# A change to a kernel

A Trainium2 kernel in raw Bass. Each change is traced through the code before it is run; then its result is given, and at the end why.

## The inputs

From the reference program:

~~~python
kernel_name = 'mk_xattn_ffn_d2_seqx_r2_54a787'
~~~

The reference program's inputs, by name, type and shape:

~~~text
x: float32 [2, 2048, 512]
ctx_1024: float32 [2, 128, 512]
itok_BxS_0_511: int32 [2, 2048]
L0_xattn_Wq: float32 [512, 512]
L0_xattn_Wkv: float32 [1024, 512]
L0_xattn_Wo: float32 [512, 512]
L0_ffn_rhs: float32 [512, 512]
L1_xattn_in_proj_weight: float32 [1536, 512]
L1_xattn_in_proj_bias: float32 [1536]
L1_xattn_out_w: float32 [512, 512]
L1_xattn_out_b: float32 [512]
L1_ffn_w_switch: float32 [512, 8]
L1_ffn_b_switch: float32 [8]
L1_ffn_w1: float32 [8, 512, 2048]
L1_ffn_b1: float32 [8, 2048]
L1_ffn_w2: float32 [8, 2048, 512]
L1_ffn_b2: float32 [8, 512]
~~~

## The kernel

This version passes the check below. Parts that the changes do not touch are left out, as marked.

~~~python
import numpy as np
import concourse.bass as bass
from concourse import mybir
from contextlib import ExitStack
P = 128
B, S, D = 2, 2048, 512
T = B * S
KEYS = 128
H, HD = 16, 32
KC = D // P
HPC = H // KC
SUP = 512
NSUB = SUP // P
NSUP = T // SUP
# ... lines 15 to 32 left out
def build(nc, x, ctxT, segT, seg, wq0, wkv0, wo0, rhs, wqkv1, bq1, bk1, bv1, wo1, bo1,
# ... lines 34 to 45 left out
    with ctx:
# ... lines 47 to 78 left out
        xs0 = sb("xs0", [P, NSUB, ROW], fp32)
# ... lines 80 to 139 left out
        LAST = NS - 1
        def raw_of(s, m):
            if s == LAST and m >= KC // 2:
                return c_raw_last[:, m - KC // 2, :]
            return c_raw[:, (KC * s + m) % RING, :]
        def c_of(s):
            return (c_full, cT_hi, cT_lo) if s < LAST else (c_full_last, qT_lo, qT_hi)
        def xn_of(s):
            return probs if s == LAST - 1 else xn
        def xs_of(s):
            return xs0 if s < NSUP or (s - NSUP) % 2 else xs1
        attn.close()
        moe = ExitStack()
        ctx.enter_context(moe)
        def mb(name, shape, dt):
            return moe.enter_context(nc.sbuf_tensor(name, shape, dt))
        NR = NU
        w1_raw = mb("w1_raw", [P, NR, KC, UF], fp32)
        w2_raw = mb("w2_raw", [P, NR, UC, D], fp32)
        w2_hi, w2_lo = mb("w2_hi", [P, 2, UC, D], f32r), mb("w2_lo", [P, 2, UC, D], f32r)
        tT_hi, tT_lo = mb("tT_hi", [P, KC, CAP], f32r), mb("tT_lo", [P, KC, CAP], f32r)
        hid = mb("hid", [P, 2, UC, CAP], fp32)
        h_hi, h_lo = mb("h_hi", [P, 2, UC, CAP], f32r), mb("h_lo", [P, 2, UC, CAP], f32r)
        w1_hi, w1_lo = mb("w1_hi", [P, 2, KC, UF], f32r), mb("w1_lo", [P, 2, KC, UF], f32r)
        tok = mb("tok", [P, RT, ROW], fp32)
        tokn = mb("tokn", [P, RT, D], fp32)
        b2_sb = mb("b2_sb", [P, D], fp32)
        y_sb = mb("y_sb", [P, RT, D], fp32)
        e_moments = mb("e_moments", [P, RT, 6], fp32)
        e_mean_var = mb("e_mean_var", [P, RT, 2], fp32)
        e_var_eps = mb("e_var_eps", [P, RT], fp32)
        e_rstd = mb("e_rstd", [P, RT], fp32)
        tok_id = mb("tok_id", [P, RT], u32)
        banks = [ctx.enter_context(nc.psum_tensor(f"bank{i}", [P, 512], fp32)) for i in range(8)]
# ... lines 174 to 180 stand in the diff
            return (o_bank, pv_bank if s < LAST - 2 else q_bank)[j % 2]
        def log_bank(s):
            return q_bank if s in (LAST - 2, LAST) else pv_bank
        def counts(s):
            return log_bank(s)[:, 2 * NSUB * E:(3 * NSUB + 1) * E]
        z_bank = (pv_bank, o_bank)
        f_bank = (st_bank[0], st_bank[1], q_bank, o_bank)
        def r_bank(m, j):
            return (st_bank[j], (st_bank[2], st_bank[3], pv_bank, q_bank)[j])[m == KC - 1]
        ld_w = {n: sem("ld_" + n) for n in
                ("ctx", "wk0", "wv0", "wk1", "wv1", "wq0", "wo0", "wq1", "wo1", "rhs", "small", "bv", "bo")}
        consts_ready, pool_step, dve_step = sem("consts_ready"), sem("pool_step"), sem("dve_step")
        bias_scaled, dve_consts, met = sem("bias_scaled"), sem("dve_consts"), sem("met")
        k_done, k_hi_done, k_lo_done, krow_done = sem("k_done"), sem("k_hi_done"), sem("k_lo_done"), sem("krow_done")
        v_done, v_evac = sem("v_done"), sem("v_evac")
        wq_hi_done, wq_done, wo_hi_done, wo_done = (sem("wq_hi_done"), sem("wq_done"),
                                                    sem("wo_hi_done"), sem("wo_done"))
        zrow_done, slot_zero = sem("zrow_done"), sem("slot_zero")
        rhs_amax, rhs_T, rhs_col, rhs_row, rhs_evac, rhs_done = (
            sem("rhs_amax"), sem("rhs_T"), sem("rhs_col"), sem("rhs_row"), sem("rhs_evac"), sem("rhs_done"))
        xa_load = [sem(f"xa_load{j}") for j in range(NSUB)]
        xb_load = [sem(f"xb_load{j}") for j in range(NSUB)]
        seg_load, seg_clamped, seg_step = sem("seg_load"), sem("seg_clamped"), sem("seg_step")
        sets_done, ln_col, sets_ready = sem("sets_done"), sem("ln_col"), sem("sets_ready")
        x_stats, x_aggr, x_var, x_rstd, x_shift, xn_done = (sem("x_stats"), sem("x_aggr"), sem("x_var"),
                                                            sem("x_rstd"), sem("x_shift"), sem("xn_done"))
        xT_done, xT_hi_done, xT_lo_done = sem("xT_done"), sem("xT_hi_done"), sem("xT_lo_done")
        q_done, q_hi_done, q_lo_done = sem("q_done"), sem("q_hi_done"), sem("q_lo_done")
        r_done, max_done, m_done, aux_done = sem("r_done"), sem("max_done"), sem("m_done"), sem("aux_done")
        st_done, exp_done = sem("st_done"), sem("exp_done")
        pv_done, craw_done, sum_done = sem("pv_done"), sem("craw_done"), sem("sum_done")
        inv_done, inv_store, invb_load = sem("inv_done"), sem("inv_store"), sem("invb_load")
        c_mul, c_hi_done, c_lo_done = sem("c_mul"), sem("c_hi_done"), sem("c_lo_done")
        o_done, res_done, xb_biased = sem("o_done"), sem("res_done"), sem("xb_biased")
# ... lines 215 to 221 left out
        r_step, r_negtop, r_exp, r_hot, r_cum, r_place, r_slot, r_plain = (
            sem("r_step"), sem("r_negtop"), sem("r_exp"), sem("r_hot"), sem("r_cum"), sem("r_place"),
            sem("r_slot"), sem("r_plain"))
        plain_store, plain_late, slot_store = sem("plain_store"), sem("plain_late"), sem("slot_store")
# ... lines 226 to 252 left out
        def wait(e, s, v):
            if not isinstance(v, int) or v > 0:
                e.wait_ge(s, v)
# ... lines 256 to 266 left out
        def _(sp):
# ... lines 268 to 320 left out
            def inverse_rows(s):
                sp.wait_ge(inv_done, 2 * (s + 1))
                load(inv_dram[s % 2, :, :].rearrange("g (m n) -> (g m) n", m=KC), inv[0:P:8, :], inv_store)
                sp.wait_ge(inv_store, 16 * (s + 1))
                if s < LAST:
                    wait(sp, o_done, NSUB * s)
                else:
                    sp.wait_ge(st_done, HPC * KC * NS)
                for g in range(HPC):
                    load(c_of(s)[0][head(g), :, :].rearrange("p m n -> p (m n)"),
                         inv_dram[s % 2, g:g + 1, :].to_broadcast([HD, KC * SUP]), invb_load)
            def bias_rows(s, j):
                sp.wait_ge(res_done, NSUB * (s - 1) + j + 1)
                load_x(s, j, xb, xb_load)
            def plain_rows(s, j):
                n = NSUB * (s - NSUP) + j
                sp.wait_ge(r_plain, n + 1)
                load(out_tiles[n, :, :], xn_of(s)[:, j, :], plain_store if s < LAST - 1 else plain_late)
            for i in range(-2, NS - 1):
# ... lines 340 to 350 left out
                if i == 0:
                    sp.wait_ge(wo_done, 1)
                    load(w_stage, chunked(rhs), ld_w["rhs"])
                if i == 3:
                    sp.wait_ge(rhs_done, KC)
                    load(w_stage, chunked(wqkv1[:, 0:D]), ld_w["wq1"])
                if i == 7:
                    sp.wait_ge(wq_done, 2)
                    load(w_stage, chunked(wo1), ld_w["wo1"])
                    sp.wait_ge(slot_zero, 16 * E * RT)
                    load(bo_sb, bo1.to_broadcast([P, D]), ld_w["bo"])
                if real(O):
                    inverse_rows(O)
                if i == 1:
                    sp.wait_ge(v_done, 2 * B)
                    for j in range(NSUB):
                        load_x(0, j, xb, xb_load)
                if real(TT):
                    bias_rows(O, NSUB - 1)
                    for j in range(NSUB):
                        n = NSUB * TT + j
                        if layer(TT) == 0:
                            sp.wait_ge(x2_done, n + 1)
                            load(x2_tiles[n, :, :], xs0[:, j, 0:D], x2_store[j])
                        else:
                            plain_rows(TT, j)
                if real(O):
                    for j in range(NSUB - 1):
                        bias_rows(O + 1, j)
                if 2 <= i < 6:
                    sp.wait_ge(zrow_done, 1)
                    for n in range(NSUB * (i - 2), NSUB * (i - 1)):
# ... lines 383 to 395 stand in the diff
                    sp.wait_ge(c_mul, KC * NS)
                w1_load(0, u)
            for j in range(NSUB):
                plain_rows(LAST - 1, j)
            sp.wait_ge(st_done, HPC * KC * NS)
            for u in range(NU):
                w2_load(0, u)
            for j in range(NSUB):
                plain_rows(LAST, j)
            sp.wait_ge(slot_store, SLOTS_ALL)
            sp.wait_ge(plain_store, PLAIN_ALL)
            sp.wait_ge(plain_late, LATE_ALL)
            rows_load(0)
            expert(0, True, units=False)
            with sp.Fori(1, E - 1) as e:
                expert(e, True)
            expert(E - 1, False)
        @block.gpsimd
        def _(pool):
            g_ = nc.gpsimd
            steps = [0]
            def step(ins):
                steps[0] += 1
                ins.then_inc(pool_step, 1)
                pool.wait_ge(pool_step, steps[0])
            def sets(s):
                pool.wait_ge(seg_load, 16 * (s + 1))
                pool.wait_ge(sets_ready, 1)
                g_.tensor_scalar(seg_f[:, :], seg_row[:, :], 0.0, float(KEYS - 1 + LOOKBACK),
                                 ALU.max, ALU.min).then_inc(seg_clamped, 1)
                pool.wait_ge(seg_clamped, s + 1)
                g_.tensor_scalar(seg_f[:, :], seg_f[:, :], set_add[:, 0:1], set_inv[:, 0:1],
# ... lines 428 to 512 left out
            def scatter_rows(s):
                wait_apart(pool, r_slot, s - NSUP + 1)
                if s == NSUP:
                    pool.wait_ge(slot_zero, 16 * E * RT)
                for j in range(NSUB):
                    pool.indirect_dma_start(
                        slots_dram, bass.IndirectOffsetOnAxis(ap=slot[:, j:j + 1], axis=0),
                        xs_of(s)[:, j, :], None, bounds_check=E * CAP - 1, oob_is_err=False).then_inc(slot_store, 16)
            for i in range(-2, NS - 1):
                F, X, O, TT = i + 1, i + 2, i - 1, i - 2
                mid = real(i)
                int8_tail = real(TT) and layer(TT) == 0
                if i == -2:
                    continue
                if real(TT):
                    tail_root(TT, 1)
                if real(O) and layer(O) == 1:
                    for j in range(NSUB):
                        bias_xb(O, j)
                if int8_tail:
                    add_residual(TT, 0)
                    add_residual(TT, 1)
                if real(X) and X > 0:
                    x_root(X)
                if int8_tail:
                    add_residual(TT, 2)
                    add_residual(TT, 3)
                if real(F) and layer(F) == 0:
                    ln_columns(F)
                if F == NSUP:
                    pool.wait_ge(m_done, NSUP)
                    g_.memset(negm[:, :, :, KC:KC + 2], 0.0).then_inc(ln_col, 1)
                if real(TT) and layer(TT) == 1:
                    scatter_rows(TT)
                if 0 <= X < NSUP and X > 0:
                    sets(X)
                if real(O):
                    tail_root(O, 0)
# ... lines 551 to 561 stand in the diff
            tail_root(LAST, 1)
            scatter_rows(LAST - 1)
            scatter_rows(LAST)
            def roots(e):
                inverse_root(e_var_eps[:, :], e_mean_var[:, :, 1], e_rstd[:, :], e_aggr, RT * (e + 1),
                             e_rstd_step, e + 1, e_rstd_done)
            def scatter(e):
                for r in range(RT):
                    wait_apart(pool, e_yout, RT * e + r + 1)
                    pool.indirect_dma_start(
                        out, bass.IndirectOffsetOnAxis(ap=tok_id[:, r:r + 1], axis=0),
                        y_sb[:, r, :], None, bounds_check=T - 1, oob_is_err=False).then_inc(y_store, 16)
            roots(0)
            pool.wait_ge(plain_store, PLAIN_ALL)
            pool.wait_ge(plain_late, LATE_ALL)
            with pool.Fori(0, E - 1) as e:
                roots(e + 1)
                scatter(e)
            scatter(E - 1)
            pool.wait_ge(y_store, 16 * E * RT)
        @block.scalar
        def _(act):
            a = nc.scalar
            def k_high(L, m):
                act.wait_ge(k_done, KC * L + m + 1)
                src = (st_bank[2], st_bank[3], pv_bank, o_bank)[m] if L == 0 else o_bank
                src = src[:, 0:B * KEYS].rearrange("p (b n) -> p b n", b=B)
                if L == 0:
                    a.activation(kT_hi[:, L, :, m, :], src, ACT.Copy).then_inc(k_hi_done, 1)
                else:
                    a.activation(kT_hi[:, L, :, m, :], src, ACT.Identity, bias=bk_sb[:, m:m + 1]).then_inc(k_hi_done, 1)
            def k_rows(s):
# ... lines 594 to 599 left out
            def exps(s, m):
                for g in range(HPC):
# ... lines 602 to 604 left out
                    a.activation(probs[:, g, :], st_bank[g][:, :], ACT.Exp).then_inc(exp_done, 1)
# ... lines 606 to 623 left out
            def c_high(s, m):
                act.wait_ge(c_mul, KC * s + m + 1)
                if s < LAST:
                    wait(act, o_done, NSUB * s)
                else:
                    act.wait_ge(st_done, HPC * KC * NS)
                full, hi, lo = c_of(s)
                a.activation(hi[:, m, :], full[:, m, :], ACT.Copy).then_inc(c_hi_done, 1)
# ... lines 632 to 636 left out
            def x_high(s, j):
                act.wait_ge(xT_done, NSUB * s + j + 1)
                wait(act, q_done, KC * s)
                a.activation(xT_hi[:, :, cols128(j)],
                             st_bank[X_BANK[j]][:, :].rearrange("p (k t) -> p k t", k=KC),
                             ACT.Copy).then_inc(xT_hi_done, 1)
            def aux_copy(s):
                act.wait_ge(m_done, s + 1)
                wait(act, st_done, HPC * KC * s)
                a.activation(aux[:, :], st_bank[3][:, :], ACT.Copy).then_inc(aux_done, 1)
# ... lines 647 to 708 left out
            for i in range(-2, NS - 1):
# ... lines 710 to 712 left out
                if i > -2:
# ... lines 714 to 749 left out
                    if oo:
                        for m in range(KC):
                            c_high(O, m)
# ... lines 753 to 765 left out
                    if mid:
                        c_copy(i, 2)
                    if mid:
                        exps(i, 3)
                    if fr:
                        q_high(F, 3)
                    if i == NSUP - 2:
                        wq_high(1)
                    if i == 0:
                        k_high(1, 3)
                if xx:
                    x_high(X, 0)
                    x_high(X, 1)
                if i > -2 and oo:
                    tail_norm(O, 0)
                    tail_norm(O, 1)
                if xx:
                    x_high(X, 2)
                    x_high(X, 3)
                if mid:
                    c_copy(i, 3)
                if fr:
                    aux_copy(F)
                if i > -2 and oo and layer(O) == 0:
                    quantise(O, 0)
            route_copy(LAST - 2, 0)
            route_copy(LAST - 2, 1)
            exps(LAST, 0)
            tail_norm(LAST - 2, 2)
            tail_norm(LAST - 2, 3)
            c_copy(LAST, 0)
            exps(LAST, 1)
# ... lines 798 to 809 stand in the diff
            tail_norm(LAST - 1, 1)
            for m in range(KC):
                c_high(LAST, m)
            route_copy(LAST - 1, 0)
            route_copy(LAST - 1, 1)
            tail_norm(LAST - 1, 2)
            tail_norm(LAST - 1, 3)
            route_copy(LAST - 1, 2)
            route_copy(LAST - 1, 3)
            logits_bias(LAST - 1)
            choice_exp(LAST - 1)
            tail_norm(LAST, 0)
            tail_norm(LAST, 1)
            route_copy(LAST, 0)
            route_copy(LAST, 1)
            tail_norm(LAST, 2)
            tail_norm(LAST, 3)
            route_copy(LAST, 2)
            route_copy(LAST, 3)
            logits_bias(LAST)
            choice_exp(LAST)
            def w1_high(e, u):
                act.wait_ge(w_load[0][u], 16 * (e + 1))
                wait(act, e_h, RT * (NU * e + u - 1))
                a.activation(w1_hi[:, u % 2, :, :], w1_raw[:, u, :, :], ACT.Copy).then_inc(w_hi_done[0], 1)
            def w2_high(e, u):
                act.wait_ge(w_load[1][u], 16 * (e + 1))
                wait(act, e_y, NU * e + u - 1)
                a.activation(w2_hi[:, u % 2, :, :], w2_raw[:, u, :, :], ACT.Copy).then_inc(w_hi_done[1], 1)
            def hidden(e, u):
                c = NU * e + u
                wait(act, e_hlo, c - 1)
# ... lines 842 to 882 left out
        def _(dve):
# ... lines 884 to 902 left out
            def k_low(L, m):
                dve.wait_ge(k_hi_done, KC * L + m + 1)
                src = (st_bank[2], st_bank[3], pv_bank, o_bank)[m] if L == 0 else o_bank
# ... lines 906 to 912 left out
            def v_copy(L, b):
                dve.wait_ge(v_done, B * L + b + 1)
                if L == 0:
                    v.tensor_copy(v_sb[:, L, b, :], o_bank[:, :]).then_inc(v_evac, 1)
                else:
                    dve.wait_ge(ld_w["bv"], 16)
                    v.tensor_tensor(v_sb[:, L, b, :], o_bank[:, :], bv_sb[:, :], ALU.add).then_inc(v_evac, 1)
# ... lines 920 to 943 left out
            def rhs_columns():
                dve.wait_ge(rhs_T, 1)
                v.tensor_reduce(amax[:, :], o_bank[:, :].rearrange("p (c k) -> p c k", c=KC), AX.X,
                                ALU.max).then_inc(rhs_col, 1)
            def rhs_scale():
                dve.wait_ge(rhs_row, 1)
                step(v.tensor_scalar(rscale[:, :], o_bank[:, :], 1e-12, float(np.float32(1) / np.float32(127)),
# ... lines 951 to 993 left out
            def x_low(s, j):
                dve.wait_ge(xT_hi_done, NSUB * s + j + 1)
                v.tensor_tensor(xT_lo[:, :, cols128(j)],
                                st_bank[X_BANK[j]][:, :].rearrange("p (k t) -> p k t", k=KC),
# ... lines 998 to 1003 left out
                else:
                    v.scalar_tensor_tensor(qT_lo[:, m, :], q_bank[:, :], bq_sb[:, m:m + 1],
                                           qT_hi[:, m, :].bitcast(fp32), ALU.add, ALU.subtract)\
                        .then_inc(q_lo_done, 1)
            def inverse(s, h):
                half = slice(SUP // 2 * h, SUP // 2 * (h + 1))
                if h == 0:
                    dve.wait_ge(sum_done, KC * (s + 1))
                    wait(dve, inv_store, 16 * s)
                v.reciprocal(inv[:, half], sum_bank[:, half]).then_inc(inv_done, 1)
            def c_scale(s, m):
                n = KC * s + m
                if m == 0:
                    dve.wait_ge(invb_load, 16 * HPC * (s + 1))
                    dve.wait_ge(craw_done, KC * (s + 1))
                full = c_of(s)[0]
                v.tensor_tensor(full[:, m, :], raw_of(s, m), full[:, m, :],
                                ALU.mult).then_inc(c_mul, 1)
            def c_low(s, m):
                dve.wait_ge(c_hi_done, KC * s + m + 1)
                full, hi, lo = c_of(s)
                v.tensor_tensor(lo[:, m, :], full[:, m, :], hi[:, m, :].bitcast(fp32),
                                ALU.subtract).then_inc(c_lo_done, 1)
            def residual(s, j):
                dve.wait_ge(o_done, NSUB * s + j + 1)
                if layer(s) == 0:
                    dve.wait_ge(xb_load[j], 16 * (s + 1))
                    wait(dve, x2_store[j], 16 * s)
                    if s == 0:
                        dve.wait_ge(v_done, 2 * B)
                else:
                    dve.wait_ge(xb_biased, NSUB * (s - NSUP) + j + 1)
# ... lines 1036 to 1041 stand in the diff
                    dve.wait_ge(res_done, NSUB * s + j + 1)
                    v.bn_stats(t_moments[:, j, :], xs_of(s)[:, j, 0:D]).then_inc(t_stats, 1)
                for j in (2 * h, 2 * h + 1):
                    wait_apart(dve, t_stats, NSUB * s + j + 1)
                    v.bn_aggr(t_mean_var[:, j, :], t_moments[:, j, :]).then_inc(t_aggr, 1)
            def tail_shift(s, h):
                two = slice(2 * h, 2 * h + 2)
                dve.wait_ge(t_rstd_done, 2 * s + h + 1)
                v.scalar_tensor_tensor(t_shift[:, two], t_mean_var[:, two, 0], -1.0, t_rstd[:, two],
                                       ALU.mult, ALU.mult).then_inc(t_shift_done, 1)
            def token_scale(s, h):
                two = slice(2 * h, 2 * h + 2)
                for j in (2 * h, 2 * h + 1):
                    dve.wait_ge(tn_done, NSUB * s + j + 1)
                    v.tensor_reduce(amax[:, j:j + 1], xn[:, j, :], AX.X, ALU.max,
                                    apply_absolute_value=True).then_inc(f_amax, 1)
                dve.wait_ge(f_amax, NSUB * s + 2 * h + 2)
                v.tensor_scalar(lscale[:, two], amax[:, two], 1e-12, float(np.float32(1) / np.float32(127)),
                                ALU.max, ALU.mult).then_inc(f_scale, 1)
                dve.wait_ge(f_scale, 2 * s + h + 1)
                v.reciprocal(linv[:, two], lscale[:, two]).then_inc(f_linv, 1)
            def dequantise(s, j):
                dve.wait_ge(f_acc, NSUB * s + j + 1)
                v.scalar_tensor_tensor(xn[:, j, :], f_bank[j][:, :], lscale[:, j:j + 1], rscale[:, :],
                                       ALU.mult, ALU.mult).then_inc(f_deq, 1)
            count = [0]
            def link(ins):
                count[0] += 1
                ins.then_inc(r_step, 1)
                dve.wait_ge(r_step, count[0])
            def mark(ins):
                count[0] += 1
                ins.then_inc(r_step, 1)
            def choose(s):
                n = s - NSUP
                dve.wait_ge(r_lt, n + 1)
                v.tensor_copy(logits[:, :, :], log_bank(s)[:, 0:NSUB * E].rearrange("p (j e) -> p j e", e=E))\
                    .then_inc(r_lt_evac, 1)
                wait_apart(dve, r_lt_evac, n + 1)
                for j in range(NSUB):
                    mark(v.max(top8[:, j, :], logits[:, j, :]))
                dve.wait_ge(r_step, count[0])
                v.tensor_tensor(expl[:, :, :], logits[:, :, :],
                                top8[:, :, 0:1].to_broadcast([P, NSUB, E]), ALU.subtract).then_inc(r_negtop, 1)
                for j in range(NSUB):
                    mark(v.max_index(top_at[:, j, :], top8[:, j, :], logits[:, j, :]))
                dve.wait_ge(r_step, count[0])
                link(v.tensor_copy(route[:, :], top_at[:, :, 0]))
                v.tensor_tensor(onehot[:, :, :], lane8[:, :].unsqueeze(1).to_broadcast([P, NSUB, E]),
                                route[:, :].unsqueeze(2).to_broadcast([P, NSUB, E]), ALU.is_equal)\
                    .then_inc(r_hot, 1)
            def place_tokens(s):
                n = s - NSUP
                dve.wait_ge(r_exp, n + 1)
                link(v.tensor_reduce(psum_e[:, :], expl[:, :, :], AX.X, ALU.add))
                link(v.reciprocal(pmax[:, :], psum_e[:, :]))
                link(v.reciprocal(psum_e[:, :], pmax[:, :]))
                link(v.tensor_tensor(scale_t[:, :], pmax[:, :], psum_e[:, :], ALU.mult))
                dve.wait_ge(r_cum, n + 1)
                link(v.tensor_tensor(place[:, :, :], counts(s)[:, 0:NSUB * E].rearrange("p (j e) -> p j e", e=E),
                                     carry[:, :].unsqueeze(1).to_broadcast([P, NSUB, E]), ALU.add))
                link(v.tensor_tensor(carry[:, :], counts(s)[:, NSUB * E:(NSUB + 1) * E], carry[:, :], ALU.add))
                dve.sem_inc(r_place, 1)
                link(v.tensor_tensor(place[:, :, :], place[:, :, :], onehot[:, :, :], ALU.mult))
                link(v.tensor_reduce(pos[:, :], place[:, :, :], AX.X, ALU.add))
                mark(v.tensor_scalar(full[:, :], pos[:, :], CAP + 0.5, float(NOWHERE), ALU.is_gt, ALU.mult))
                link(v.scalar_tensor_tensor(slot_f[:, :], route[:, :], float(CAP), pos[:, :], ALU.mult, ALU.add))
                link(v.tensor_tensor(slot_f[:, :], slot_f[:, :], full[:, :], ALU.add))
                mark(v.tensor_copy(xs_of(s)[:, :, D + 1], scale_t[:, :]))
                mark(v.tensor_copy(xs_of(s)[:, :, D].bitcast(i32), token_num[:, NSUB * n:NSUB * (n + 1)]))
                wait(dve, slot_store, 16 * NSUB * n)
                v.tensor_scalar(slot[:, :], slot_f[:, :], -1.0, 0.0, ALU.add, ALU.add).then_inc(r_slot, 1)
                assert count[0] == ROUTE_STEPS * (n + 1)
            def plain(s, j):
                v.scalar_tensor_tensor(xn_of(s)[:, j, :], xn_of(s)[:, j, :], scale_t[:, j:j + 1], xs_of(s)[:, j, 0:D],
                                       ALU.mult, ALU.add).then_inc(r_plain, 1)
# ... lines 1118 to 1135 left out
            for i in range(-2, NS - 1):
# ... lines 1137 to 1139 left out
                if i > -2:
                    if oo:
                        inverse(O, 0)
                        inverse(O, 1)
                    if tt:
                        residual(TT, 3)
                        tail_stat(TT, 1)
                        tail_shift(TT, 1)
# ... lines 1148 to 1163 left out
                    if oo:
                        for m in range(KC):
                            c_scale(O, m)
# ... lines 1167 to 1180 left out
                    if oo:
                        for m in range(KC):
                            c_low(O, m)
                    if xx:
                        x_shifts(X)
                    if route_tail:
                        choose(TT)
# ... lines 1188 to 1193 left out
                    if route_tail:
                        place_tokens(TT)
# ... lines 1196 to 1200 left out
                    if oo:
                        residual(O, 0)
# ... lines 1203 to 1211 left out
                        k_low(1, 3)
                    if fr:
                        row_max(F, 2)
                    if i == NSUP - 2:
                        wq_low(1)
                    if oo:
                        residual(O, 1)
                        tail_stat(O, 0)
                if xx:
                    x_low(X, 0)
                    x_low(X, 1)
                if i > -2:
                    if oo:
                        tail_shift(O, 0)
                    if fr:
                        row_max(F, 3)
                    if i == 0:
                        v_copy(1, 0)
                    if oo:
                        residual(O, 2)
                if xx:
                    x_low(X, 2)
                    x_low(X, 3)
                if i > -2 and oo and layer(O) == 0:
                    token_scale(O, 0)
            inverse(LAST - 1, 0)
            inverse(LAST - 1, 1)
            residual(LAST - 2, 3)
            tail_stat(LAST - 2, 1)
            tail_shift(LAST - 2, 1)
            for m in range(KC):
# ... lines 1243 to 1276 stand in the diff
            place_tokens(LAST)
            for j in range(NSUB):
                plain(LAST, j)
            def w1_low(e, u):
                dve.wait_ge(w_hi_done[0], NU * e + u + 1)
                v.tensor_tensor(w1_lo[:, u % 2, :, :], w1_raw[:, u, :, :], w1_hi[:, u % 2, :, :].bitcast(fp32),
                                ALU.subtract).then_inc(w_lo_done[0], 1)
            def w2_low(e, u):
                dve.wait_ge(w_hi_done[1], NU * e + u + 1)
                v.tensor_tensor(w2_lo[:, u % 2, :, :], w2_raw[:, u, :, :], w2_hi[:, u % 2, :, :].bitcast(fp32),
                                ALU.subtract).then_inc(w_lo_done[1], 1)
            def rows_low(e):
                for r in range(RT):
                    dve.wait_ge(e_T_hi, RT * e + r + 1)
                    v.tensor_tensor(tT_lo[:, :, cols128(r)], tt_bank[r][:, :].rearrange("p (k t) -> p k t", k=KC),
                                    tT_hi[:, :, cols128(r)].bitcast(fp32), ALU.subtract).then_inc(e_T_lo, 1)
            def rows_norm(e):
                dve.wait_ge(tokn_load, 16 * RT * (e + 1))
                for r in range(RT):
                    v.bn_stats(e_moments[:, r, :], tokn[:, r, :]).then_inc(e_stats, 1)
                aggregate(RT, e_moments, e_mean_var, e_stats, e_aggr, e)
                dve.wait_ge(e_rstd_done, e + 1)
                for r in range(RT):
                    v.tensor_scalar(tokn[:, r, :], tokn[:, r, :], e_mean_var[:, r, 0:1], e_rstd[:, r:r + 1],
                                    ALU.subtract, ALU.mult).then_inc(e_xn, 1)
            def hidden_low(e, u):
                c = NU * e + u
                dve.wait_ge(e_hhi, c + 1)
                wait(dve, e_y, c - 1)
                v.tensor_tensor(h_lo[:, u % 2, :, :], hid[:, u % 2, :, :], h_hi[:, u % 2, :, :].bitcast(fp32),
                                ALU.subtract).then_inc(e_hlo, 1)
            def results(e):
# ... lines 1309 to 1349 left out
        def _(pe):
            t = nc.tensor
            def project_k(L, m):
# ... lines 1353 to 1358 left out
                dst = (st_bank[2], st_bank[3], pv_bank, o_bank)[m] if L == 0 else o_bank
# ... lines 1360 to 1363 left out
            def project_v(L, b):
# ... lines 1365 to 1370 left out
                for k in range(KC):
                    mm = t.matmul(o_bank[:, :], ctxT_sb[:, k, b * KEYS:(b + 1) * KEYS], wv_stage[L][:, k, :],
                                  start=(k == 0), stop=(k == KC - 1))
                mm.then_inc(v_done, 1)
            def x_transpose(s, j):
# ... lines 1376 to 1380 left out
                for k in range(KC):
                    mm = t.transpose(st_bank[X_BANK[j]][:, cols128(k)], xa[:, j, cols128(k)], ident[:, :])
# ... lines 1383 to 1424 left out
            def maxima(s):
# ... lines 1426 to 1430 left out
                for j in range(NSUB):
                    mm = t.transpose(st_bank[3][:, cols128(j)], negm[:, j, :, :].rearrange("p g c -> p (g c)"),
                                     ident[:, :])
                mm.then_inc(m_done, 1)
            def scores(s, m):
# ... lines 1436 to 1451 left out
                for n, (kk, qq) in enumerate(passes):
                    for g in range(HPC):
                        t.matmul(st_bank[g][:, :], kk[head(g), L, b, m, :], qq[head(g), m, :],
                                 start=(n == 0), stop=False)
                if L == 0:
                    for g in range(HPC):
                        t.matmul(st_bank[g][:, :], k_sets[head(g), :], q_sets[head(g), s % 2, :],
                                 start=False, stop=False)
                for g in range(HPC):
                    t.matmul(st_bank[g][:, :], kaux[head(g), m, :], aux[head(g), :],
# ... lines 1462 to 1464 left out
                pe.wait_ge(exp_done, n)
                wait(pe, craw_done, KC * s + m)
                if m == 0:
                    if NSUP <= s - 2 < LAST - 2:
                        pe.wait_ge(rt_evac, NSUB * (s - 2 - NSUP) + 2)
                    if s == 0:
                        pe.wait_ge(v_evac, B)
                    wait(pe, inv_done, 2 * s)
                    if 0 <= s - 2 < NSUP:
                        pe.wait_ge(f_T_evac, 2 * (s - 2) + 1)
                elif m == 1 and NSUP <= s - 2 < LAST - 2:
                    pe.wait_ge(r_log_evac, s - 2 - NSUP + 1)
                elif m == 2 and NSUP <= s - 2 < LAST - 2:
                    pe.wait_ge(r_place, s - 2 - NSUP + 1)
                elif m == KC - 1 and real(s + 1):
                    pe.wait_ge(max_done, NSUB * (KC * (s + 1) + 3) + 3)
                for g in range(HPC):
                    h = HPC * m + g
                    mm = t.matmul(pv_bank[head(g), :], v_sb[:, L, b, HD * h:HD * (h + 1)],
                                  probs[:, g, :], start=True, stop=True, tile_position=(0, HD * g))
                mm.then_inc(pv_done, 1)
                for g in range(HPC):
                    mm = t.matmul(sum_bank[head(g), :], ones_sum[:, m, :], probs[:, g, :],
                                  start=(m == 0), stop=(m == KC - 1), tile_position=(0, HD * g))
                mm.then_inc(sum_done, 1)
            def project_out(s, j):
                if j == 0:
                    pe.wait_ge(wo_done, layer(s) + 1)
                    if s == 0:
                        pe.wait_ge(rhs_evac, 1)
                    if 0 <= s - 1 < NSUP:
# ... lines 1496 to 1502 stand in the diff
                        pe.wait_ge(c_lo_done, KC * s + k + 1)
                    mm = mm3(out_bank(s, j)[:, :], c_hi[:, k, cols128(j)], c_lo[:, k, cols128(j)],
                             wo_hi[:, k, :], wo_lo[:, k, :], k == 0, k == KC - 1)
                mm.then_inc(o_done, 1)
            def int8_transpose(s, h):
                pe.wait_ge(f_z, NSUB * s + 2 * h + 2)
                if h == 0:
                    pe.wait_ge(craw_done, KC * (s + 2))
                else:
                    pe.wait_ge(res_done, NSUB * (s + 1))
                bank = z_bank[h][:, :].bitcast(bf16)
                for r in range(2):
                    for k in range(KC):
                        mm = t.transpose(bank[:, cols128(KC * r + k)], zb[:, r, cols128(k)], identb[:, :])
                mm.then_inc(f_T, 1)
            def int8_product(s, j):
                pe.wait_ge(f_T_evac, 2 * s + j // 2 + 1)
                if j == 0:
                    pe.wait_ge(rhs_done, KC)
                if j < 2:
                    pe.wait_ge(exp_done, HPC * KC * (s + 2) + j + 1)
                elif j == 2:
                    pe.wait_ge(q_lo_done, KC * (s + 3) + 2)
                for k in range(KC):
                    mm = t.matmul(f_bank[j][:, :], zT[:, j % 2, k, :], rq[:, k, :], start=(k == 0), stop=(k == KC - 1))
                mm.then_inc(f_acc, 1)
            def route_transpose(s, j):
                n = s - NSUP
                pe.wait_ge(tn_done, NSUB * s + j + 1)
                if s >= LAST - 1:
                    pe.wait_ge(rt_evac, NSUB * n + j - 1)
                elif j == 0:
                    pe.wait_ge(res_done, NSUB * (s + 1))
# ... lines 1536 to 1579 left out
            def rhs_transpose():
                pe.wait_ge(rhs_amax, 1)
                pe.wait_ge(v_evac, 2 * B)
                for c in range(KC):
                    mm = t.transpose(o_bank[:, cols128(c)], xn[:, 0, cols128(c)], ident[:, :])
                mm.then_inc(rhs_T, 1)
            def rhs_spread():
                pe.wait_ge(rhs_col, 1)
                for c in range(KC):
                    mm = t.transpose(o_bank[:, cols128(c)], amax[:, c:c + 1].to_broadcast([P, P]), ident[:, :])
# ... lines 1590 to 1601 left out
            for i in range(-2, NS - 1):
# ... lines 1603 to 1605 left out
                if i > -2:
# ... lines 1607 to 1661 left out
                    if oo:
                        project_out(O, 0)
# ... lines 1664 to 1667 left out
                        project_k(1, 3)
                    if fr:
                        project_q(F, 3)
                        row_scores(F, 2)
                    if oo:
                        project_out(O, 1)
                if xx:
                    x_transpose(X, 0)
                    x_transpose(X, 1)
                if i > -2:
                    if fr:
                        row_scores(F, 3)
                    if oo:
                        project_out(O, 2)
                    if i == 0:
                        project_v(1, 0)
                if xx:
                    x_transpose(X, 2)
                    x_transpose(X, 3)
                if mid:
                    weighted(i, 3)
                if fr:
                    maxima(F)
                if oo:
                    project_out(O, 3)
            route_transpose(LAST - 2, 0)
            route_transpose(LAST - 2, 1)
            scores(LAST, 0)
            weighted(LAST, 0)
            scores(LAST, 1)
            route_transpose(LAST - 2, 2)
            route_transpose(LAST - 2, 3)
# ... lines 1700 to 1713 stand in the diff
            project_out(LAST, 0)
            route_transpose(LAST - 1, 2)
            route_transpose(LAST - 1, 3)
            project_out(LAST, 1)
            route_logits(LAST - 1)
            project_out(LAST, 2)
            logits_back(LAST - 1)
            project_out(LAST, 3)
            route_counts(LAST - 1)
            for j in range(NSUB):
                route_transpose(LAST, j)
            route_logits(LAST)
            logits_back(LAST)
            route_counts(LAST)
            def rows_transpose(e):
                for r in range(RT):
                    pe.wait_ge(e_xn, RT * e + r + 1)
                    wait(pe, e_T_lo, RT * (e - 1) + r + 1)
                    for k in range(KC):
                        mm = t.transpose(tt_bank[r][:, cols128(k)], tokn[:, r, cols128(k)], ident[:, :])
                    mm.then_inc(e_T, 1)
            def hidden(e, u):
                c = NU * e + u
                pe.wait_ge(w_lo_done[0], c + 1)
                if u == 0:
                    pe.wait_ge(e_T_lo, RT * (e + 1))
                wait(pe, e_relu, UC * (c - 1))
                for f in range(UC):
                    dst = hT_bank[u % 2][f // 2][:, CAP * (f % 2):CAP * (f % 2 + 1)]
                    for k in range(KC):
                        mm = mm3(dst, w1_hi[:, u % 2, k, cols128(f)], w1_lo[:, u % 2, k, cols128(f)],
# ... lines 1745 to 1804 left out
~~~

## The check

Each version is built for the chip and then run in the instruction-level simulator with its race detector on. The run must end, and the outputs must be finite and agree with the reference within bounds. A version can fail by a data race, a semaphore race, a deadlock, NaN or inf, wrong values, a read of memory that it has not written, or a refusal by the build. The simulator fills memory that was never written with NaN and refuses most reads of bytes that still belong to an earlier tile.

## Change 1, to the kernel above

~~~diff
--- before.py
+++ after.py
@@ -174,7 +174,7 @@
         st_bank, pv_bank, sum_bank, o_bank, q_bank = banks[0:4], banks[4], banks[5], banks[6], banks[7]
         hT_bank, y_bank, tt_bank = (banks[0:2], banks[6:8]), banks[2:4], banks[4:6]
         def out_bank(s, j):
-            return st_bank[0] if s >= LAST - 1 and j % 2 else o_bank
+            return st_bank[0] if (s, j) in ((LAST - 1, 2), (LAST, 1), (LAST, 3)) else o_bank
         def rt_bank(s, j):
             if s >= LAST - 1:
                 return st_bank[1 + j % 2]
@@ -383,13 +383,13 @@
                         load(slot_tiles[n, :, :], zrow[:, :], slot_zero)
             inverse_rows(LAST - 1)
             bias_rows(LAST - 1, NSUB - 1)
-            inverse_rows(LAST)
             bias_rows(LAST, 0)
             bias_rows(LAST, 1)
+            inverse_rows(LAST)
+            bias_rows(LAST, 2)
+            bias_rows(LAST, 3)
             for j in range(NSUB):
                 plain_rows(LAST - 2, j)
-            bias_rows(LAST, 2)
-            bias_rows(LAST, 3)
             sp.wait_ge(q_done, KC * NS)
             for u in range(NU):
                 if u == NU // 2:
@@ -551,11 +551,11 @@
             tail_root(LAST - 2, 1)
             for j in range(NSUB):
                 bias_xb(LAST - 1, j)
-            scatter_rows(LAST - 2)
             tail_root(LAST - 1, 0)
             bias_xb(LAST, 0)
             bias_xb(LAST, 1)
             tail_root(LAST - 1, 1)
+            scatter_rows(LAST - 2)
             bias_xb(LAST, 2)
             bias_xb(LAST, 3)
             tail_root(LAST, 0)
@@ -798,12 +798,12 @@
             route_copy(LAST - 2, 2)
             route_copy(LAST - 2, 3)
             c_copy(LAST, 1)
+            for m in range(KC):
+                c_high(LAST - 1, m)
             exps(LAST, 2)
             logits_bias(LAST - 2)
             c_copy(LAST, 2)
             exps(LAST, 3)
-            for m in range(KC):
-                c_high(LAST - 1, m)
             c_copy(LAST, 3)
             choice_exp(LAST - 2)
             tail_norm(LAST - 1, 0)
@@ -1036,6 +1036,8 @@
                     wait(dve, slot_store, 16 * NSUB * (s - NSUP - 1))
                     if s in (NSUP, NSUP + 1):
                         dve.wait_ge(x2_store[j], 16 * NSUP)
+                    if s == LAST:
+                        dve.wait_ge(r_plain, NSUB * (LAST - 1 - NSUP))
                 v.tensor_tensor(xs_of(s)[:, j, 0:D], out_bank(s, j)[:, :], xb[:, j, :], ALU.add).then_inc(res_done, 1)
             def tail_stat(s, h):
                 for j in (2 * h, 2 * h + 1):
@@ -1243,34 +1245,34 @@
                 c_scale(LAST - 1, m)
             for m in range(KC):
                 c_low(LAST - 1, m)
-            inverse(LAST, 0)
-            inverse(LAST, 1)
             residual(LAST - 1, 0)
             choose(LAST - 2)
             residual(LAST - 1, 1)
-            place_tokens(LAST - 2)
             tail_stat(LAST - 1, 0)
+            inverse(LAST, 0)
+            inverse(LAST, 1)
             residual(LAST - 1, 2)
             tail_shift(LAST - 1, 0)
+            place_tokens(LAST - 2)
+            residual(LAST - 1, 3)
+            tail_stat(LAST - 1, 1)
+            tail_shift(LAST - 1, 1)
+            for m in range(KC):
+                c_scale(LAST, m)
+            for m in range(KC):
+                c_low(LAST, m)
             for j in range(NSUB):
                 plain(LAST - 2, j)
-            residual(LAST - 1, 3)
-            tail_stat(LAST - 1, 1)
-            for m in range(KC):
-                c_scale(LAST, m)
-            tail_shift(LAST - 1, 1)
-            for m in range(KC):
-                c_low(LAST, m)
             residual(LAST, 0)
-            choose(LAST - 1)
             residual(LAST, 1)
             tail_stat(LAST, 0)
+            choose(LAST - 1)
             residual(LAST, 2)
             tail_shift(LAST, 0)
             residual(LAST, 3)
             tail_stat(LAST, 1)
+            tail_shift(LAST, 1)
             place_tokens(LAST - 1)
-            tail_shift(LAST, 1)
             for j in range(NSUB):
                 plain(LAST - 1, j)
             choose(LAST)
@@ -1496,7 +1498,10 @@
                         pe.wait_ge(f_deq, NSUB * s)
                     elif NSUP < s < LAST:
                         pe.wait_ge(rt_evac, NSUB * (s - NSUP))
-                wait(pe, res_done, NSUB * s + j - (s >= LAST - 1 and j > 0))
+                if s == LAST or (s, j) == (LAST - 1, 3):
+                    pe.wait_ge(res_done, NSUB * s + j - (j > 0))
+                else:
+                    wait(pe, res_done, NSUB * s + j)
                 c_hi, c_lo = c_of(s)[1:]
                 for k in range(KC):
                     if j == 0:
@@ -1700,14 +1705,14 @@
             weighted(LAST, 1)
             scores(LAST, 2)
             route_logits(LAST - 2)
+            project_out(LAST - 1, 0)
             weighted(LAST, 2)
             scores(LAST, 3)
             logits_back(LAST - 2)
+            project_out(LAST - 1, 1)
             weighted(LAST, 3)
-            project_out(LAST - 1, 0)
-            project_out(LAST - 1, 1)
+            project_out(LAST - 1, 2)
             route_counts(LAST - 2)
-            project_out(LAST - 1, 2)
             project_out(LAST - 1, 3)
             route_transpose(LAST - 1, 0)
             route_transpose(LAST - 1, 1)
~~~

### Trace

1. Hunks in order.
 - `out_bank`: the st_bank[0] set becomes (14,2), (15,1), (15,3), taking NS=16 and LAST=15 (NSUP=8); all others use o_bank.
 - SP: `bias_rows(LAST,0/1)` move before `inverse_rows(LAST)`, and `bias_rows(LAST,2/3)` move before `plain_rows(LAST-2)`.
 - Pool: `scatter_rows(13)` moves behind `tail_root(14,1)`.
 - ACT: `c_high(14)` moves before `exps(15,2)`.
 - DVE: `residual` gains an r_plain wait for s=15, and the tail is reordered.
 - PE: the res_done thresholds change; `project_out(14,0)`, `(14,1)` and `(14,2)` move earlier.

2. Are the o_bank and st_bank[0] reuses covered by res_done?
 - (14,0) waits 56 and (14,1) waits 57. Both are o_bank, and 57 is residual(14,0).
 - (14,2) waits 58 and uses st_bank[0].
 - (14,3) waits 56+3-1=58, which is residual(14,1), the last o_bank reader.
 - (15,0) waits 60, covering (14,3). (15,1) waits 60, and residual(14,2) is 59.
 - (15,2) waits 61, covering (15,0). (15,3) waits 62, covering (15,1).
 Each threshold covers the previous reader of its own bank.

3. Other tenants of those banks. `rt_bank(13,j)` is o_bank for even j. `elif NSUP < s < LAST: pe.wait_ge(rt_evac, NSUB * (s - NSUP))` gives 24, so all of block 13 is evacuated before (14,0). st_bank[0] holds scores(15,3) until exps(15,3). `weighted(15,3)` with `pe.wait_ge(exp_done, n)` precedes (14,2) on PE; the line defining n is left out. Block 14 transposes use st_bank[1] and [2], and its logits use pv_bank. No bank is shared.

4. Can the earlier project_out(14,0) starve?
 - It needs c_lo_done 57..60: DVE c_low(14), after ACT c_high(14), after DVE c_scale(14).
 - ACT reaches c_high(14) after c_copy(15,1), fed by weighted(15,1), earlier on PE.
 - DVE reaches c_scale(14) after tail_shift(13,1), served by Pool's first tail_root.
 - c_high's o_done 56 is project_out(13,3), already issued.
 Then exps(15,2) releases weighted(15,2) and scores(15,3). logits_bias(13) needs route_logits(13), which precedes (14,0). There is no cycle.

5. DVE middle.
 - residual(14,0), then choose(13), which needs logits_back(13). On PE that follows scores(15,3) and precedes (14,1).
 - (14,1) needs 57, issued before choose. residual(14,1) and tail_stat(14,0) follow.
 - inverse(15,0) needs sum_done 64 from weighted(15,3), behind (14,1) only.
 - residual(14,2) needs (14,2), threshold 58, met.
 - tail_shift(14,0) needs Pool tail_root(14,0), behind only the bias_xb(14) calls.
 - place_tokens(13) needs choice_exp(13), behind c_copy(15,3), and route_counts(13), behind (14,2).
 All are reachable.

6. Does Pool or SP block tail_shift(14,1)? tail_root(14,1) stands behind bias_xb(15,0/1), whose loads wait res_done 57 and 58 and are now issued before inverse_rows(15). scatter_rows(13) comes after the root and needs place_tokens(13), already past. c_scale(15) needs invb_load 1024: SP waits inv_done 32, then st_done, both available. bias_rows(15,2/3) wait 59 and 60, met by residual(14,2/3), and precede the plain rows.

7. Buffers of the last block. `xs_of(13)` and `xs_of(15)` are xs0; 14 is xs1. residual(15) waits `slot_store` 16*4*6=384, exactly scatters 8 to 13, so the delayed scatter(13) has finished reading. plain(13) also reads xs0. The added r_plain wait is 4*(14-8)=24, the total through plain(13), issued before residual(15,0) on DVE. That closes the adjacent read-then-write and cannot hang. residual(14) waits 320, through scatter(12). scatter(13) cannot contribute early: place_tokens(13) itself waits 320 before r_slot.

8. Does project_out(15) close? c_low(15) needs c_high(15), behind tail_norm(14,1), whose shift precedes it. residual(15,0) releases (15,2), and residual(15,1) releases (15,3). choose(14) needs logits_back(14), behind (15,2) at 61: met. choice_exp(14) then lets ACT reach tail_norm(15). tail_shift(15,1) before place_tokens(14) needs only Pool tail_root(15,1), ahead of scatter(14).

9. Small tensors. Could tail_root(15,0) overwrite t_rstd under tail_norm(14,1)? residual(15,0) follows c_high(15), which follows tail_norm(14,1) on ACT. For the second half, (15,3) follows route_transpose(14,3), which waits tn_done 60. t_mean_var is protected by tail_shift(14,1). scale_t is written by place_tokens(13), read by plain(13), and rewritten only in place_tokens(14). The expl and route arrays keep choose/place order.

10. Weight loads over the freed attention memory. Before w1_load, SP still passes inv_done 32, st_done, res_done 60 and r_plain 24, the last now behind c_low(15). Nothing is weakened. The bodies of tail_norm and c_copy are left out.

11. The riskiest accesses are residual(15) into xs0, closed by slot_store 384 with r_plain 24, and (14,3) into o_bank, closed by res_done 58. No fault is found, so the forecast is a pass; the remaining risk lies in omitted waits.

Verdict before the run: it passes the check (chance of passing: 83 in 100).

### Result

The version passed the check. It also gave the right result on a Trainium2 chip.

## Why change 1 passed

A near version failed with a data race:

~~~text
RaceCondition: Single-core race (core 0)
WRITE(xs0) without proper synchronization with prior op READ(xs0) which is DVE instruction #1239, but this WRITE is only synchronized with DVE instructions through #1238.
Prior Instruction I-6619 : DVE TensorScalarPtr out=[dt.float32@xn_set:[[2048, 128], [1, 512]]] in=[dt.float32@xn_set:[[2048, 128], [1, 512]], dt.float32@scale_t_set:[[4, 128], [1, 1]], dt.float32@xs0_set:[[2064, 128], [1, 512]]] op0=AluOpType.mult reverse0=False op1=AluOpType.add reverse1=False apply_transpose=False is_tensor_scalar_addr=False is_scalar_tensor_tensor=True is_tensor_tensor_scan=False negate_second_output=False  update:S[r_plain]++1
[cut]
~~~

From that version to this one:

~~~diff
--- before.py
+++ after.py
@@ -1037,4 +1037,6 @@
                     if s in (NSUP, NSUP + 1):
                         dve.wait_ge(x2_store[j], 16 * NSUP)
+                    if s == LAST:
+                        dve.wait_ge(r_plain, NSUB * (LAST - 1 - NSUP))
                 v.tensor_tensor(xs_of(s)[:, j, 0:D], out_bank(s, j)[:, :], xb[:, j, :], ALU.add).then_inc(res_done, 1)
             def tail_stat(s, h):
~~~

The easiest place to break was `xs0`. `xs_of(13)` and `xs_of(15)` are both `xs0`, and the reordered DVE tail issues `residual(LAST, 0)` directly after the four `plain(LAST - 2, j)` calls that read it.

In the kernel before the change, `c_scale(LAST, m)` and `c_low(LAST, m)` came after those reads. The chain `c_mul`, `c_hi_done`, `c_lo_done`, `o_done` therefore tied residual(15,0) to DVE work later than the reads. Now both stand before `plain`, and so does residual(14,3), for whose `res_done` 60 project_out(15,0) waits, so `o_done` no longer covers the reads. The wait `slot_store` 16·4·6 = 384 covers only Pool's scatters of blocks 8 to 13.

The added `dve.wait_ge(r_plain, NSUB * (LAST - 1 - NSUP))` asks for 24, the increments of `plain` for blocks 8 to 13. The near version lacks exactly these two lines. Its message names the `xs0` read that increments `r_plain`, and says the write is ordered only through DVE #1238, not #1239. The pair is plain(13,0) and residual(15,0): both touch `xs0[:, 0, 0:D]`, while plain(13,3) reads `xs0[:, 3, 0:D]`, which residual(15,0) does not write. DVE #1238 is then c_low(15,3), the last DVE instruction that `o_done` covers, and plain(13,0) directly follows it.

The deciding rule, that DVE issue order does not order this write after the read, comes from the message. The Trainium skill's Vector page reports measured stale reads for same-engine read-after-write; it measures no such write-after-read. The near version's effect on a chip is not run.

The trace in hindsight. Step 7 decided it: it named the adjacent read-then-write in `xs0` and closed it with `r_plain` 24. Two side remarks in step 5 are false. "behind (14,1) only": weighted(15,3) also stands behind weighted(15,2), scores(15,3) and `logits_back(LAST - 2)`. "behind only the bias_xb(14) calls": `tail_root(LAST - 2, 1)` also precedes tail_root(14,0). Neither alters reachability. The other counts hold, including 58 for (14,3), 384 and 1024. Steps 3, 9 and 10 rested partly on left-out bodies, such as `tail_norm` and the source of `n` in `weighted`; the pass settles those doubts for the simulator, and the chip run gave the right result.

To carry over. When DVE work is reordered so that a buffer's reader is directly followed by its next writer, check whether the semaphore chain that used to cover the read now starts before it, and if so require a wait counted through the last read or an explicit drain.
